# A change to a kernel

A Trainium2 kernel in raw Bass. Each change is traced through the code before it is run; then its result is given, and at the end why.

## The inputs

From the reference program:

~~~python
kernel_name = 'mk_conv_preact_d2_conv_nhwc384_r2_5b3025'
~~~

The reference program's inputs, by name, type and shape:

~~~text
x: float32 [16, 56, 56, 192]
L0_conv_A: float32 [192, 192]
L0_conv_Bm: float32 [192, 192]
L0_conv_Cm: float32 [192, 192]
L0_conv_ln1_w: float32 [192]
L0_conv_ln1_b: float32 [192]
L0_conv_ln2_w: float32 [192]
L0_conv_ln2_b: float32 [192]
L0_conv_W1: float32 [192, 768]
L0_conv_b1: float32 [768]
L0_conv_W2: float32 [768, 192]
L0_conv_b2: float32 [192]
L1_conv_qkv_w: float32 [576, 192]
L1_conv_qkv_b: float32 [576]
L1_conv_proj_w: float32 [192, 192]
L1_conv_proj_b: float32 [192]
L1_conv_rpb_table: float32 [169, 12]
~~~

## The kernel

This version passes the check below. Parts that the changes do not touch are left out, as marked.

~~~python
from contextlib import ExitStack
import numpy as np
import concourse.bass as bass
from concourse import mybir
fp32 = mybir.dt.float32
f32r = mybir.dt.float32r
ALU = mybir.AluOpType
ACT = mybir.ActivationFunctionType
AX = mybir.AxisListType
IMGS, SIDE, C = 16, 56, 192
WS = 7
CELLS = SIDE // WS
WINS = CELLS * CELLS
T = WS * WS
SHIFT = 3
GROUPS, CG = 32, C // 32
HID = 4 * C
HEADS, HD = 12, 16
# ... lines 19 to 24 stand in the diff
NTOK = TPC * P
FT = HID // P
STEPS = T * CHUNKS
GN_EPS = LN_EPS = 1e-5
UNITS = CELLS * IMGS
SLOT = 64
UP = CELLS // 2
CROW = CELLS + 2
def cell_tokens():
    return [(int(i < SHIFT), int(j < SHIFT), i, j) for i in range(WS) for j in range(WS)]
def upto(engine, semaphore, count):
    if isinstance(count, int) and count <= 0:
        return
    engine.wait_ge(semaphore, count)
def build(nc, x, A, Bm, Cm, ln1, ln2, W1, b1, W2, b2,
          qkvT, qkv_b, projT, proj_b, rpb, image_mean, identity, onehot, shift_mask, group_of, out):
    top = ExitStack()
    def sem(name):
        return top.enter_context(nc.semaphore(name))
    with top:
        x1_cells = nc.dram_tensor("x1_cells", [CROW, IMGS, CROW, T, C], fp32).ap()
        TH = P // GROUPS
        def keep(name, shape):
            return top.enter_context(nc.sbuf_tensor(name, shape, fp32))
        ident = keep("ident", [P, P])
        img_mean = keep("img_mean", [P, 2])
# ... lines 51 to 61 left out
        with ExitStack() as ctx:
            def sb(name, shape, dt=fp32, where=ctx):
                return where.enter_context(nc.sbuf_tensor(name, shape, dt))
            def ps(name, shape, where=ctx):
                return where.enter_context(nc.psum_tensor(name, shape, fp32))
# ... lines 67 to 76 left out
            with ExitStack() as pre:
# ... lines 78 to 100 left out
                block = pre.enter_context(nc.Block())
                @block.sync
# ... lines 103 to 107 left out
                @block.scalar
                def _(act):
                    for dst, src in ((ident[:, :], identity), (img_mean[:, :], image_mean),
# ... lines 111 to 121 left out
                @block.gpsimd
# ... lines 123 to 136 left out
                @block.vector
                def _(dve):
# ... lines 139 to 166 left out
                    dve.tensor_copy(hbias[0:CB, 1:2], ps_g[0:CB, 1:2])
# ... lines 168 to 181 left out
                    for a, tab in enumerate((R1, M1)):
                        last = dve.tensor_copy(tab[:, :, :].rearrange("p k (g e) -> p (k g) e", e=CG),
# ... lines 184 to 186 left out
                @block.tensor
                def _(pe):
                    pe.wait_ge(s_w, 16 * WEIGHT_LOADS)
                    rows = (P, CB)
# ... lines 191 to 206 left out
                    for a in range(2):
                        for h in range(2):
                            last = pe.matmul(ps_g[:, 256 * a + P * h:256 * a + P * (h + 1)],
                                             gwide[:, 4 * a + 2 * h:4 * a + 2 * h + 2, :].rearrange("p q w -> p (q w)"),
                                             ident[:, :], start=True, stop=True)
# ... lines 212 to 267 left out
            def there(n):
                return not isinstance(n, int) or 0 <= n < STEPS
            block = ctx.enter_context(nc.Block())
            @block.sync
            def _(sp):
                def slot(t, c):
                    n = CHUNKS * t + c
                    if there(n + 2):
                        upto(sp, s_res, n + 1)
# ... lines 277 to 279 left out
                    if there(n - 1):
# ... lines 281 to 285 left out
                        for q in range(2):
                            imgs = slice(2 * TPC * d + q, 2 * TPC * (d + 1), 2)
                            base = q * WINS
                            rows, cols = bass.ds(1 - a, CELLS), bass.ds(1 - b, CELLS)
                            row, col = bass.ds(CELLS + 1 - a, 1), bass.ds(CELLS + 1 - b, 1)
# ... lines 291 to 293 left out
                            parts += [(x1[d][base:base + CELLS, :, :],
                                       x1_cells[row, imgs, cols, bass.ds(u, 1), :]
                                       .rearrange("r k w t c -> (r w) k (t c)")),
                                      (x1[d][base:base + WINS:CELLS, :, :],
                                       x1_cells[rows, imgs, col, bass.ds(u, 1), :]
                                       .rearrange("r k w t c -> (r w) k (t c)")),
                                      (x1[d][base:base + 1, :, :],
                                       x1_cells[row, imgs, col, bass.ds(u, 1), :]
# ... lines 302 to 307 left out
            @block.scalar
            def _(act):
                act.wait_ge(s_init, 1)
                def upper_parts(hi, full):
                    act.activation(hi[:, 0, :], full[:, 0, :], ACT.Copy)
                    return act.activation(hi[0:CB, 1, :], full[0:CB, 1, :], ACT.Copy)
                def slot(t, c):
                    n = CHUNKS * t + c
                    if there(n + 1):
                        d = 1 - c
                        act.wait_ge(s_scan, n + 2)
                        upto(act, s_cm, n)
                        for k, rows in enumerate((P, CB)):
# ... lines 321 to 326 left out
                    if there(n):
                        for f in range(FT):
                            act.wait_ge(s_w1, FT * n + f + 1)
                            if f == 0:
                                upto(act, s_w2, n)
# ... lines 332 to 338 left out
                    if there(n + 2):
                        act.wait_ge(s_t1, n + 3)
                        upto(act, s_scan, n + 1)
                        upper_parts(xn_hi[c], ps_h).then_inc(s_xh, 1)
                slots(act, slot)
            @block.gpsimd
            def _(pool):
# ... lines 346 to 349 left out
                def slot(t, c):
                    n = CHUNKS * t + c
                    if there(n + 1):
                        d = 1 - c
                        pool.wait_ge(s_gs, n + 2)
                        upto(pool, s_x1, n)
# ... lines 356 to 369 left out
                    if there(n - 1):
                        d = 1 - c
                        pool.wait_ge(s_x1, n)
                        upto(pool, s_acc2, n - 1)
                        upto(pool, s_acc1, n - 1)
# ... lines 375 to 381 left out
            @block.vector
            def _(dve):
                def lower_parts(hi, lo, full, bias=None):
                    for k, rows, dst in ((0, P, lo[:, :]), (1, CB, hi[CB:P, 1, :])):
# ... lines 386 to 392 left out
                def x1_half(b, half, partial, count):
                    tiles = slice(2 * half, 2 * half + 2)
# ... lines 395 to 398 left out
                def slot(t, c):
                    n = CHUNKS * t + c
                    if there(n + 2):
                        dve.wait_ge(s_x[c], 16 * (t + 2))
                        upto(dve, s_t1, n + 1)
                        r = slice(TPC * c, TPC * (c + 1))
# ... lines 405 to 461 left out
                    if there(n + 1):
# ... lines 463 to 466 left out
                        upto(dve, s_t2, n + 1)
# ... lines 468 to 471 left out
                    if there(n):
                        dve.wait_ge(s_w2a, n + 1)
                        if not isinstance(n, int) or n >= 2:
# ... lines 475 to 478 left out
            @block.tensor
            def _(pe):
                pe.wait_ge(s_init, 1)
                def transposes(dst, src):
                    for k in range(TPC):
                        pe.transpose(dst[:, 0, P * k:P * (k + 1)], src[:, k, 0:P], ident[:, :])
                    for k in range(TPC):
                        last = pe.transpose(dst[0:CB, 1, P * k:P * (k + 1)], src[:, k, P:C], ident[:, :])
# ... lines 487 to 497 left out
                def slot(t, c):
                    n = CHUNKS * t + c
                    if there(n + 1):
                        d = 1 - c
                        pe.wait_ge(s_xl, n + 2)
                        upto(pe, s_hl, n)
                        for m, rows in enumerate((P, CB)):
                            cols = slice(P * m, P * m + rows)
# ... lines 506 to 509 left out
                    if there(n):
                        pe.wait_ge(s_y, n + 1)
                        upto(pe, s_gelu, FT * n)
# ... lines 513 to 516 left out
                    if there(n):
                        pe.wait_ge(s_yl, n + 1)
                        for f in range(FT):
                            if f >= 2:
                                pe.wait_ge(s_gelu, FT * n + f - 1)
                            terms = W_1.terms(y_hi, y_lo, slice(P * f, P * (f + 1)))
# ... lines 523 to 525 left out
                    if there(n + 1):
                        d = 1 - c
                        pe.wait_ge(s_hl, n + 2)
                        upto(pe, s_y, n + 1)
                        upto(pe, s_rsum, n + 1)
                        for k in range(TPC):
                            terms = W_C.terms(h_hi[d], h_lo[d], slice(0, C), lambda v: v[:, P * k:P * (k + 1)])
# ... lines 533 to 535 left out
                    if there(n + 2):
                        pe.wait_ge(s_xn, n + 3)
                        upto(pe, s_hl, n + 2)
                        transposes(ps_h, xn[c]).then_inc(s_t1, 1)
                    if there(n):
                        upto(pe, s_x1, n)
# ... lines 542 to 545 left out
        bias_tab = [[top.enter_context(nc.sbuf_tensor(f"bias_{r}{k}", [P, HEADS, T], fp32)) for k in range(2)]
                    for r in range(2)]
        with ExitStack() as ctx:
            def sb(name, shape, dt=fp32):
                return ctx.enter_context(nc.sbuf_tensor(name, shape, dt))
            def ps(name, shape):
                return ctx.enter_context(nc.psum_tensor(name, shape, fp32))
            NG = NT * GROUPS
            RPB = (2 * WS - 1) ** 2
            hot0, hot1 = sb("hot0", [P, T, T]), sb("hot1", [RPB - P, T, T])
            tab0, tab1 = sb("tab0", [P, HEADS]), sb("tab1", [RPB - P, HEADS])
            mask = sb("mask", [P, 4, T])
            pm2 = sb("pm2", [P, 2, NG])
            mean2, var2 = (sb(f"{w}2", [GROUPS, IMGS]) for w in ("mean", "var"))
            tab2 = sb("tab2", [GROUPS, 2, IMGS])
            groups = sb("groups", [GROUPS, C])
            shift2 = sb("shift2", [P, 2, IMGS])
            PARAMS = 7
            params = sb("params", [P, IMGS, PARAMS])
            base = sb("base", [P, HEADS, T])
            MB = 512 // HEADS
            s_l = sem("tables_loaded")
            s_v2, s_p2, s_m2 = sem("gn2_steps"), sem("gn2_rstd"), sem("gn2_sums")
            s_e2, s_sh2, s_q2 = sem("gn2_by_channel"), sem("gn2_shifts"), sem("gn2_shifts_projected")
            s_par = sem("unit_parameters_ready")
            s_b2 = sem("bias_gathered")
            NW = 2 * UP
            T2 = 2 * T
# ... lines 574 to 581 stand in the diff
            bqkv = sb("bqkv", [P, 5])
            pbb = sb("pbb", [P, C])
            xb = [sb(f"xb{b}", [P, UP, C]) for b in range(2)]
            par = [sb(f"par{b}", [P, PARAMS]) for b in range(2)]
            vb = [sb(f"vb{b}", [P, 2]) for b in range(2)]
            rs = [sb(f"rs{b}", [P, UP, C]) for b in range(2)]
            yo = [sb(f"yo{b}", [P, UP, C]) for b in range(2)]
            x_hi, x_lo = sb("x_hi", [P, 2, UW], f32r), sb("x_lo", [P, UW], f32r)
            Q = [sb(f"Q{b}", [P, 2, NW, SLOT]) for b in range(2)]
            K = sb("K", [P, 2, NW, T])
            Kp = [sb(f"Kp{b}", [P, 2, HB, NW, T]) for b in range(2)]
            V = sb("V", [P, UP, C])
            Vx = [sb(f"Vx{b}", [P, NW, 2 * HD * JP]) for b in range(2)]
            L = [sb(f"L{b}", [P, HEADS, T]) for b in range(UP)]
            E = [sb(f"E{b}", [P, HEADS, T]) for b in range(UP)]
            mx = [sb(f"mx{b}", [P, HEADS]) for b in range(UP)]
            sm = [sb(f"sm{b}", [P, HEADS]) for b in range(UP)]
            ri = [sb(f"ri{b}", [P, HEADS]) for b in range(UP)]
            PT = [sb(f"PT{b}", [P, JP, T2]) for b in range(2)]
            oT = [[sb(f"oT{b}{p}", [P, 2, T2]) for p in range(UP)] for b in range(2)]
            ps_s = ps("ps_s", [P, 2, 512])
            ps_t = ps("ps_t", [P, 2, 512])
            ps_v = ps("ps_v", [P, 512])
            OUT0, TURN, QK, VAL, OUT1 = 0, 1, 3, 6, 8
            banks = [ps(f"ps_w{b}", [P, 512]) for b in range(3)]
# ... lines 607 to 614 stand in the diff
                v = 2 * i + c + 1
                if not isinstance(v, int) or v >= 1:
                    engine.wait_ge(s_vx[c], 16 * V_SPREADS * (i + 1))
            s_w3, s_i3 = sem("attention_weights_loaded"), sem("attention_init")
            s_pad, s_tabs = sem("attention_pads_set"), sem("tables_done")
            s_xb = [sem(f"unit_loaded{b}") for b in range(2)]
            s_vb = sem("value_bias_kept")
            s_tx, s_xh, s_xl = sem("unit_transposed"), sem("unit_upper_parts"), sem("unit_lower_parts")
            s_ws3 = sem("attention_weights_upper_parts")
            s_qk, s_qkm, s_qb = sem("queries_keys_summed"), sem("queries_keys_masked"), sem("queries_b_masked")
            s_kp = [sem(f"keys_spread{b}") for b in range(2)]
            s_v, s_vc = sem("v_summed"), [sem(f"v_copied{half}") for half in range(2)]
            s_vx = [sem(f"v_spread{b}") for b in range(2)]
            s_sc, s_lg, s_mx = sem("scores_summed"), sem("logits"), sem("row_maxima")
            s_sub, s_sbp = sem("maxima_off_first_heads"), sem("maxima_off_last_heads")
            HS = HEADS // 2
            s_ex, s_sm, s_ri, s_nm = sem("exponentials"), sem("row_sums"), sem("row_reciprocals"), sem("probabilities")
            s_pt, s_ptc = sem("probs_transposed"), sem("probs_copied")
            s_pv, s_o = sem("values_summed"), sem("heads_ready")
            s_pj, s_yo = sem("projected"), sem("unit_out_ready")
            s_rs = sem("unit_residual")
            s_so = [sem(f"unit_stored{b}") for b in range(2)]
            LOADS = 1 + 1
            WEIGHT_LOADS3 = 5
            K_SPREADS = 2 * HB
            CHUNK_OF = (1, 2, 0)
            V_SPREADS = 2 * 2
            block = ctx.enter_context(nc.Block())
            def units(engine, slot):
                last_row = IMGS * (CELLS - 1)
                for u in range(-2, 4):
                    slot(u // 2, u % 2, 0)
                with engine.Fori(2, last_row // 2) as i:
                    slot(i, 0, 0)
                    slot(i, 1, 0)
                with engine.Fori(last_row // 2, UNITS // 2 - 1) as i:
                    slot(i, 0, 1)
                    slot(i, 1, 1)
                for u in (UNITS - 2, UNITS - 1, UNITS):
                    slot(u // 2, u % 2, 1)
            def is_unit(u):
# ... lines 656 to 663 stand in the diff
                                 (groups[:, :], group_of), (tab0[:, :], rpb[0:P]), (tab1[:, :], rpb[P:RPB]), (mask[:, :, :], shift_mask)):
                    sp.dma_start(dst, src).then_inc(s_l, 16)
                for dst, src in ((raw[:, :, :], qkvT.rearrange("(k p) n -> p k n", p=P)),
                                 (wp[:, 0, :], projT[0:P]), (wp[0:CB, 1, :], projT[P:C]),
                                 (bqkv[:, :], qkv_b),
                                 (pbb[:, :], proj_b.partition_broadcast(P))):
                    sp.dma_start(dst, src).then_inc(s_w3, 16)
                sp.wait_ge(s_par, 1)
                x1_rows = x1_cells.rearrange("r k w t c -> (r k) w t c")
                def load(i, c):
                    u = 2 * i + c
                    src = x1_rows[bass.ds(u + IMGS, 1), 1:1 + NW, :, :].rearrange("u (p w) t c -> (u w t) p c", w=2)
                    sp.dma_start(xb[c][0:T2, :, :], src).then_inc(s_xb[c], 16)
                    sp.dma_start(par[c][:, :], params[:, bass.ds(u % IMGS, 1), :].rearrange("p u s -> p (u s)"))\
                      .then_inc(s_xb[c], 16)
                def slot(i, c, r):
                    u = 2 * i + c
                    if is_unit(u + 2):
                        upto(sp, s_rs, u + 1)
                        upto(sp, s_vb, u + 1)
                        load(i + 1, c)
                    if is_unit(u + 1):
                        d = 1 - c
                        sp.wait_ge(s_qkm, 3 * (u + 1) + 1)
                        for k, count in ((1, CB), (0, P)):
                            if k == 0:
                                sp.wait_ge(s_qkm, 3 * (u + 1) + 2)
                            for e in range(HB):
                                rows = slice(e, count, HB)
                                sp.dma_start(Kp[d][rows, k, e, :, :], K[rows, k, :, :]).then_inc(s_kp[d], 16)
                        for half in range(2):
                            sp.wait_ge(s_vc[half], u + 2)
                        for w in range(2):
                            for e in range(2):
                                sp.dma_start(Vx[d][T * e:T * (e + 1), w:NW:2, JP * HD * e:JP * HD * (e + 1)],
                                             V[T * w:T * (w + 1), :, JP * HD * e:JP * HD * (e + 1)])\
                                  .then_inc(s_vx[d], 16)
                    if is_unit(u - 1):
                        d = 1 - c
                        sp.wait_ge(s_yo, 2 * u)
                        sp.dma_start(out[bass.ds(u - 1, 1), :, :, :, :].rearrange("u p w t c -> (u w t) p c"),
                                     yo[d][0:T2, :, :]).then_inc(s_so[d], 16)
# ... lines 706 to 708 left out
            @block.gpsimd
            def _(pool):
# ... lines 711 to 713 left out
                pool.memset(Q[0][:, :, :, :], 0.0)
                pool.memset(Kp[0][:, :, :, :, :], 0.0)
                for b in range(2):
                    for p in range(UP):
# ... lines 718 to 725 left out
                def norm(u, p):
                    k = UP * u + p
                    pool.wait_ge(s_ri, k + 1)
                    e = E[p][:, :, :]
                    pool.tensor_tensor(e, e, ri[p][:, :].unsqueeze(2).to_broadcast([P, HEADS, T]), ALU.mult)\
                        .then_inc(s_nm, 1)
                def less_max(u, p):
                    pool.wait_ge(s_mx, UP * u + p + 1)
                    l = L[p][:, HS:HEADS, :]
                    pool.tensor_tensor(l, l, mx[p][:, HS:HEADS].unsqueeze(2).to_broadcast([P, HEADS - HS, T]),
                                       ALU.subtract).then_inc(s_sbp, 1)
                def slot(i, c, r):
                    u = 2 * i + c
                    for p in range(UP):
                        pu, pp = (u, p - 1) if p else (u - 1, UP - 1)
                        if is_unit(pu):
                            norm(pu, pp)
                        if is_unit(u):
                            less_max(u, p)
                        if is_unit(u) and p == 0:
                            pool.wait_ge(s_xb[c], 16 * LOADS * (i + 1))
                            upto(pool, s_yo, 2 * (u - 1))
                            pool.tensor_tensor(rs[c][0:T2, :, :], xb[c][0:T2, :, :],
                                               pbb[0:T2, :].unsqueeze(1).to_broadcast([T2, UP, C]), ALU.add)\
                                .then_inc(s_rs, 1)
                        if is_unit(u + 1) and p == 3:
                            v, d = u + 1, 1 - c
                            pool.wait_ge(s_qkm, 3 * v + 3)
                            pool.wait_ge(s_qb, v + 1)
                            upto(pool, s_o, UP * (v - 1))
                            pool.tensor_tensor(vb[d][:, :], par[d][:, 5:7], bqkv[:, 3:5], ALU.add).then_inc(s_vb, 1)
                units(pool, slot)
            @block.scalar
            def _(act):
# ... lines 760 to 765 left out
                def upper(i, c, h):
                    v, d, rows = 2 * i + c + 1, 1 - c, slice(0, CB if h else P)
                    act.wait_ge(s_tx, 2 * v + h + 1)
                    if h == 0:
                        upto(act, s_v, 2 * v)
                    act.activation(x_hi[rows, h, :], ps_w(TURN + h)[rows, 0:UW], ACT.Copy,
                                   scale=par[d][rows, h:h + 1]).then_inc(s_xh, 1)
                def evacuated(i, c, step):
                    v, d, m = 2 * i + c + 1, 1 - c, CHUNK_OF[step]
                    full = ps_w(QK + step)[:, 0:UW].rearrange("p (w t) -> p w t", t=T)
                    act.wait_ge(s_qk, 3 * v + step + 1)
                    if m == 0:
                        upto(act, s_sc, UP * (v - 1))
                        last = act.activation(Q[d][:, 0, :, 0:T], full, ACT.Identity, bias=par[d][:, 2:3])
                    else:
                        rows, k = (CB, 1) if m == 1 else (P, 0)
                        if m == 1 and (not isinstance(v, int) or v >= 1):
                            act.wait_ge(s_kp[1 - d], 16 * K_SPREADS * (i + 1))
                        last = act.activation(K[0:rows, k, :, :], full[0:rows], ACT.Identity,
                                              bias=par[d][0:rows, 2 + m:3 + m])
                    last.then_inc(s_qkm, 1)
                def slot(i, c, r):
                    u = 2 * i + c
                    nxt = is_unit(u + 1)
                    for p in range(UP):
                        pu, pp = (u, p - 1) if p else (u - 1, UP - 1)
                        if is_unit(pu):
                            k = UP * u + p - 1
                            act.wait_ge(s_sub, k + 1)
                            act.wait_ge(s_sbp, k + 1)
                            upto(act, s_pt, k - 3)
                            act.activation(E[pp][:, :, :], L[pp][:, :, :], ACT.Exp).then_inc(s_ex, 1)
                        if nxt and p == 2:
                            evacuated(i, c, 1)
                        lu, lc, lp = lagged(u, c, p)
                        k = UP * u + p - 2
# ... lines 802 to 809 stand in the diff
                        if nxt and p == 2:
                            evacuated(i, c, 2)
                        if nxt and p == 3:
                            act.wait_ge(s_v, 2 * (u + 1) + 2)
                            copied(act, i, c)
                            act.activation(V[0:T2, 2:4, :], v_sum(1), ACT.Copy).then_inc(s_vc[1], 1)
                        if nxt and p == 0:
                            upper(i, c, 0)
                        if is_unit(lu):
                            act.wait_ge(s_pv, k + 1)
                            upto(act, s_pj, 2 * (lu - 1))
                            act.wait_ge(s_vb, lu + 1)
                            for h, rows in enumerate((P, CB)):
                                last = act.activation(oT[lc][lp][0:rows, h, :], ps_v[0:rows, h * T2:(h + 1) * T2],
                                                      ACT.Identity, bias=vb[lc][0:rows, h:h + 1])
                            last.then_inc(s_o, 1)
                        if nxt and p == 0:
                            upper(i, c, 1)
                units(act, slot)
            @block.vector
            def _(dve):
                done = [0]
                def link(ins):
                    done[0] += 1
                    ins.then_inc(s_v2, 1)
                    dve.wait_ge(s_v2, done[0])
# ... lines 836 to 852 left out
                for h, rows in enumerate((P, CB)):
# ... lines 854 to 857 left out
                for k in range(5):
                    rows, dst = CB if k == 4 else P, params[:, :, 2 + k]
# ... lines 860 to 866 left out
                dve.memset(Q[1][:, :, :, :], 0.0)
                dve.memset(Kp[1][:, :, :, :, :], 0.0)
                dve.memset(wp[CB:P, 1, :], 0.0)
                for b in range(2):
                    last = dve.memset(Vx[b][:, :, :], 0.0)
                last.then_inc(s_i3, 1)
                dve.wait_ge(s_b2, 1)
                for w in range(2):
                    for b in range(2):
                        m0, m1 = MB * b, min(MB * (b + 1), T)
                        last = dve.tensor_copy(base[SLOT * w:SLOT * w + T, :, m0:m1],
                                               ps_b[0:T, b, 0:(m1 - m0) * HEADS].rearrange("p (m h) -> p h m", h=HEADS))
                link(last)
                for r in range(2):
                    for k in range(2):
                        last = dve.tensor_tensor(bias_tab[r][k][:, :, :], base[:, :, :],
                                                 mask[:, 2 * r + k, :].unsqueeze(1).to_broadcast([P, HEADS, T]), ALU.add)
# ... lines 884 to 886 left out
                def lower(i, c, h):
                    v, rows = 2 * i + c + 1, slice(0, CB if h else P)
                    dve.wait_ge(s_xh, 2 * v + h + 1)
                    dst = x_lo[:, :] if h == 0 else x_hi[CB:P, 1, :]
                    dve.scalar_tensor_tensor(out=dst, in0=ps_w(TURN + h)[rows, 0:UW], scalar=par[1 - c][rows, h:h + 1],
                                             in1=x_hi[rows, h, :], op0=ALU.mult, op1=ALU.subtract).then_inc(s_xl, 1)
                def queries_b(i, c):
                    v = 2 * i + c + 1
                    full = ps_w(QK)[:, 0:UW].rearrange("p (w t) -> p w t", t=T)
                    dve.wait_ge(s_qk, 3 * v + 1)
                    upto(dve, s_sc, UP * (v - 1))
                    dve.tensor_scalar(Q[1 - c][0:CB, 1, :, 0:T], full[CB:P], par[1 - c][CB:P, 3:4], None,
                                      ALU.add).then_inc(s_qb, 1)
                def finish(i, c, half):
                    v, d = 2 * i + c - 1, 1 - c
                    dve.wait_ge(s_pj, 2 * v + half + 1)
                    if half == 0:
                        dve.wait_ge(s_rs, v + 1)
                        upto(dve, s_so[d], 16 * (i if c else i - 1))
                    ab = slice(2 * half, 2 * half + 2)
                    full = ps_w(OUT1 if half else OUT0)[0:T2, 0:2 * C].rearrange("p (a c) -> p a c", a=2)
                    dve.tensor_tensor(yo[d][0:T2, ab, :], full, rs[d][0:T2, ab, :], ALU.add).then_inc(s_yo, 1)
                def slot(i, c, r):
                    u = 2 * i + c
                    nxt = is_unit(u + 1)
                    for p in range(UP):
                        k = UP * u + p
# ... lines 914 to 922 stand in the diff
                        if is_unit(pu):
                            dve.wait_ge(s_ex, k)
                            dve.tensor_reduce(sm[pp][:, :], E[pp][:, :, :], AX.X, ALU.add).then_inc(s_sm, 1)
                            dve.wait_ge(s_sm, k)
                            dve.reciprocal(ri[pp][:, :], sm[pp][:, :]).then_inc(s_ri, 1)
                        if is_unit(u):
                            dve.wait_ge(s_mx, k + 1)
                            l = L[p][:, 0:HS, :]
                            dve.tensor_tensor(l, l, mx[p][:, 0:HS].unsqueeze(2).to_broadcast([P, HS, T]),
                                              ALU.subtract).then_inc(s_sub, 1)
                        if is_unit(u - 1) and p == 0:
                            finish(i, c, 0)
                        if nxt and p == 0:
                            lower(i, c, 0)
                            lower(i, c, 1)
                        if nxt and p == 1:
                            queries_b(i, c)
                        if nxt and p == 2:
                            dve.wait_ge(s_v, 2 * (u + 1) + 1)
                            copied(dve, i, c)
                            dve.tensor_copy(V[0:T2, 0:2, :], v_sum(0)).then_inc(s_vc[0], 1)
                        if is_unit(u - 1) and p == 3:
                            finish(i, c, 1)
                units(dve, slot)
            @block.tensor
            def _(pe):
# ... lines 949 to 952 left out
                                         pm2[:, a, GROUPS * k:GROUPS * (k + 1)], img_mean[:, :], start=True, stop=True)
                last.then_inc(s_m2, 1)
                pe.wait_ge(s_l, 16 * 6)
                pe.wait_ge(s_v2, 6)
                for h, rows in enumerate((P, CB)):
                    last = pe.matmul(ps_e[0:rows, 2 * IMGS * h:2 * IMGS * (h + 1)], groups[:, P * h:P * h + rows],
                                     tab2[:, :, :].rearrange("g a i -> g (a i)"), start=True, stop=True)
                last.then_inc(s_e2, 1)
                pe.wait_ge(s_w3, 16 * WEIGHT_LOADS3)
                pe.wait_ge(s_sh2, 1)
                for k in range(3 + JP):
                    if k < 3:
                        rows, col, pick = slice(0, P), IMGS * k, slice(P * k, P * (k + 1))
                    else:
                        row, j = 2 * HD * ((k - 3) % PA), k - 3
                        rows, col, pick = slice(row, row + 2 * HD), IMGS * (3 + j // PA), slice(2 * C + j, 3 * C, JP)
                    for h, count in enumerate((P, CB)):
                        last = pe.matmul(ps_q[rows, col:col + IMGS], raw[0:count, h, pick], shift2[0:count, h, :],
                                         start=(h == 0), stop=(h == 1))
                last.then_inc(s_q2, 1)
                for m in range(T):
                    dst = ps_b[0:T, m // MB, (m % MB) * HEADS:(m % MB + 1) * HEADS]
                    pe.matmul(dst, hot0[:, m, :], tab0[:, :], start=True, stop=False)
                    last = pe.matmul(dst, hot1[:, m, :], tab1[:, :], start=False, stop=True)
                last.then_inc(s_b2, 1)
                pe.wait_ge(s_w3, 16 * WEIGHT_LOADS3)
# ... lines 979 to 984 stand in the diff
                        pe.wait_ge(s_xb[d], 16 * LOADS * (i + c + 1))
                        upto(pe, s_vc[1], v)
                    else:
                        if isinstance(v, int):
                            upto(pe, s_yo, 2 * (v - 2))
                    rows = CB if h else P
                    for p in range(UP):
                        last = pe.transpose(ps_w(TURN + h)[0:rows, T2 * p:T2 * (p + 1)],
                                            xb[d][0:T2, p, P * h:P * h + rows], ident[0:T2, 0:T2])
                    last.then_inc(s_tx, 1)
                def project(i, c, step):
                    v, m = 2 * i + c + 1, CHUNK_OF[step]
                    if step == 0:
                        pe.wait_ge(s_xl, 2 * v + 2)
                        upto(pe, s_yo, 2 * (v - 2) + 1)
                    terms = W_QKV.terms(x_hi, x_lo, slice(P * m, P * (m + 1)))
                    for k, (w, x) in enumerate(terms):
                        last = pe.matmul(ps_w(QK + step)[:, 0:UW], w, x, start=(k == 0), stop=(k == len(terms) - 1))
                    last.then_inc(s_qk, 1)
                def values(i, c, half):
                    v = 2 * i + c + 1
                    pe.wait_ge(s_qkm, 3 * v + half + 1)
                    if half == 0:
                        pe.wait_ge(s_qb, v + 1)
                    for a in range(2):
                        p = 2 * half + a
                        terms = W_QKV.terms(x_hi, x_lo, slice(2 * C, 3 * C), lambda t: t[:, T2 * p:T2 * (p + 1)])
                        for k, (w, x) in enumerate(terms):
                            last = pe.matmul(ps_w(VAL + half)[0:T2, C * a:C * (a + 1)], x, w,
                                             start=(k == 0), stop=(k == len(terms) - 1))
                    last.then_inc(s_v, 1)
                def mix(i, c, half):
                    v, d = 2 * i + c - 1, 1 - c
                    pe.wait_ge(s_o, UP * v + 2 * half + 2)
                    if not is_unit(v + 2):
                        pe.wait_ge(s_vc[0], UNITS)
                        pe.wait_ge(s_yo, 2 * v)
                    elif half == 0:
                        pe.wait_ge(s_vc[0], v + 2)
                    else:
                        pe.wait_ge(s_qkm, 3 * (v + 2) + 3)
                    for a in range(2):
                        p = 2 * half + a
                        for k in range(2):
                            last = pe.matmul(ps_w(OUT1 if half else OUT0)[0:T2, C * a:C * (a + 1)],
                                             oT[d][p][:, k, :], wp[:, k, :], start=(k == 0), stop=(k == 1))
                    last.then_inc(s_pj, 1)
                def slot(i, c, r):
                    u = 2 * i + c
                    v = u + 1
# ... lines 1035 to 1059 stand in the diff
                            if p == 1:
                                project(i, c, 0)
                            if p == 2:
# ... lines 1063 to 1078 stand in the diff
                            if lp == 0:
                                pe.wait_ge(s_vx[lc], 16 * V_SPREADS * (i + 1))
# ... lines 1081 to 1098 stand in the diff
def by_window(a):
    a = np.asarray(a).reshape(NT, 2, CELLS, WS, CELLS, WS, C)
    return np.ascontiguousarray(a.transpose(0, 1, 2, 4, 3, 5, 6).reshape(NT, P, T, C))
def by_column(*vectors, rows):
    return np.ascontiguousarray(np.stack([np.asarray(v).reshape(-1, rows).T for v in vectors], 2))
def from_units(a):
    tok = np.array(cell_tokens())
    row = (WS * (np.arange(CELLS)[:, None] + tok[:, 0]) + tok[:, 2]) % SIDE
    col = (WS * (np.arange(CELLS)[:, None] + tok[:, 1]) + tok[:, 3]) % SIDE
    a = np.asarray(a).reshape(CELLS, IMGS, CELLS, T, C)
    y = np.empty((IMGS, SIDE, SIDE, C), a.dtype)
    y[np.arange(IMGS)[None, :, None, None], row[:, None, None, :], col[None, None, :, :]] = a
    return y
def shape_constants():
    f = np.float32
    part = np.arange(P)
    image_mean = (part[:, None] // WINS == np.arange(2)).astype(f) / WINS
    tok = np.array(cell_tokens())
    yi = WS * tok[:, 0] + tok[:, 2] - SHIFT
    xi = WS * tok[:, 1] + tok[:, 3] - SHIFT
    rel = (yi[:, None] - yi[None, :] + WS - 1) * (2 * WS - 1) + xi[:, None] - xi[None, :] + WS - 1
    onehot = np.zeros(((2 * WS - 1) ** 2, T, T), f)
    onehot[rel.T, np.arange(T)[:, None], np.arange(T)[None, :]] = 1
    mask = np.zeros((P, 2, 2, T), f)
    for r in range(2):
        for k in range(2):
            for w in range(2):
                apart = np.zeros((T, T), bool)
                if r:
                    apart |= tok[:, None, 0] != tok[None, :, 0]
                if k and w:
                    apart |= tok[:, None, 1] != tok[None, :, 1]
                mask[SLOT * w:SLOT * w + T, r, k] = np.where(apart, -100.0, 0.0)
    group_of = (np.arange(C)[None, :] // CG == np.arange(GROUPS)[:, None]).astype(f)
    return {"image_mean": image_mean, "group_of": group_of, "identity": np.eye(P, dtype=f),
            "onehot": onehot, "shift_mask": mask.reshape(P, 4, T)}
def kernel(**inputs):
    import concourse.bacc as bacc
    from concourse.bass_utils import run_bass_kernel_spmd
    def plain(name):
        return np.ascontiguousarray(inputs[name])
    arrays = {"x": by_window(inputs["x"])}
    twice = np.r_[0:C, P:C]
    for name in ("W2", "b2"):
        arrays[name] = plain("L0_conv_" + name)
    for name in ("A", "Bm", "Cm", "W1"):
        arrays[name] = np.ascontiguousarray(np.asarray(inputs["L0_conv_" + name])[twice])
# ... lines 1146 to 1154 stand in the diff
    biases = np.r_[columns[0:2 * C], 2 * C:3 * C, 2 * C + P:3 * C]
# ... lines 1156 to 1162 stand in the diff
    out = nc.dram_tensor("out", (UNITS, UP, 2, T, C), fp32, kind="ExternalOutput").ap()
    build(nc, **args, out=out)
    r = run_bass_kernel_spmd(nc, [{"in_" + n: a for n, a in arrays.items()}], core_ids=[0])
    return from_units(r.results[0]["out"])
~~~

## The check

Each version is built for the chip and then run in the instruction-level simulator with its race detector on. The run must end, and the outputs must be finite and agree with the reference within bounds. A version can fail by a data race, a semaphore race, a deadlock, NaN or inf, wrong values, a read of memory that it has not written, or a refusal by the build. The simulator fills memory that was never written with NaN and refuses most reads of bytes that still belong to an earlier tile.

## Change 1, to the kernel above

~~~diff
--- before.py
+++ after.py
@@ -19,6 +19,7 @@
 P = 128
 CB = C - P
 JP = HEADS // 2
+PAIR_AT = (0, 4, 2, 1, 5, 3)
 NT = IMGS // 2
 TPC = 4
 CHUNKS = NT // TPC
@@ -574,8 +575,8 @@
             UW = UP * T2
             PA = P // (2 * HD)
             JB = JP // 2
-            HB = HEADS // 3
-            QB = 256
+            HB = 2
+            SB = HEADS // 2 * T
             W_QKV = Split(ctx, "wqkv", 3 * C)
             raw = sb("raw_qkv", [P, 2, 3 * C])
             wp = sb("wp", [P, 2, C])
@@ -607,8 +608,8 @@
             def ps_w(task):
                 return banks[task % 3]
             ps_m, ps_b, ps_e, ps_q = banks[0], ps_s, banks[1], banks[2]
-            def s_block(b):
-                return ps_s[:, :, :].rearrange("p a (b n) -> p (a b) n", n=QB)[:, b, 0:HB * T]
+            def s_pair(j):
+                return ps_s[:, 2 * j // JP, T2 * (j % (JP // 2)):T2 * (j % (JP // 2) + 1)]
             def v_sum(half):
                 return ps_w(VAL + half)[0:T2, 0:2 * C].rearrange("p (a c) -> p a c", a=2)
             def copied(engine, i, c):
@@ -656,8 +657,8 @@
                 return not isinstance(u, int) or 0 <= u < UNITS
             def lagged(u, c, p):
                 return (u, c, p - 2) if p >= 2 else (u - 1, 1 - c, p + 2)
-            def key_block(b):
-                return (64 * (b // 2), b % 2)
+            def pair_rows(g):
+                return slice(2 * HD * (g % PA), 2 * HD * (g % PA + 1)), g // PA
             @block.sync
             def _(sp):
                 for dst, src in ((hot0[:, :, :], onehot[0:P]), (hot1[:, :, :], onehot[P:RPB]),
@@ -802,8 +803,8 @@
                         if is_unit(lu):
                             act.wait_ge(s_pt, k + 1)
                             upto(act, s_pv, k - 1)
-                            act.activation(PT[lp % 2][0:T2, :, :].rearrange("p (a b) (w t) -> p a (b w) t", a=2, w=2),
-                                           ps_t[0:T2, :, 0:JB * P].rearrange("p a (n t) -> p a n t", t=SLOT)[:, :, :, 0:T],
+                            act.activation(PT[lp % 2][0:T2, :, :].rearrange("p j (w t) -> p w j t", w=2),
+                                           ps_t[0:T2, :, 0:JP * SLOT].rearrange("p w (j t) -> p w j t", t=SLOT)[:, :, :, 0:T],
                                            ACT.Copy).then_inc(s_ptc, 1)
                         if nxt and p == 1:
                             evacuated(i, c, 0)
@@ -914,9 +915,9 @@
                         pu, pp = (u, p - 1) if p else (u - 1, UP - 1)
                         if is_unit(u):
                             dve.wait_ge(s_sc, k + 1)
-                            tab = bias_tab[r][p // (UP - 1)][:, :, :].rearrange("p (a h) m -> p a (h m)", a=3)
-                            dve.scalar_tensor_tensor(out=L[p][:, :, :].rearrange("p (a h) m -> p a (h m)", a=3),
-                                                     in0=s_block(slice(0, 3)), scalar=HD ** -0.5,
+                            tab = bias_tab[r][p // (UP - 1)][:, :, :].rearrange("p (a h) m -> p a (h m)", a=2)
+                            dve.scalar_tensor_tensor(out=L[p][:, :, :].rearrange("p (a h) m -> p a (h m)", a=2),
+                                                     in0=ps_s[:, :, 0:SB], scalar=HD ** -0.5,
                                                      in1=tab, op0=ALU.mult, op1=ALU.add).then_inc(s_lg, 1)
                             dve.wait_ge(s_lg, k + 1)
                             dve.tensor_reduce(mx[p][:, :], L[p][:, :, :], AX.X, ALU.max).then_inc(s_mx, 1)
@@ -979,6 +980,13 @@
                 pe.wait_ge(s_i3, 1)
                 pe.wait_ge(s_tabs, 1)
                 pe.wait_ge(s_pad, 2)
+                def scores(c, p, places):
+                    for j in places:
+                        rows, chunk = pair_rows(PAIR_AT[j])
+                        for w in range(2):
+                            last = pe.matmul(s_pair(j)[SLOT * w:SLOT * (w + 1)], Q[c][rows, chunk, 2 * p + w, :],
+                                             Kp[c][rows, chunk, :, 2 * p + w, :], start=True, stop=True)
+                    return last
                 def turn(i, c, h):
                     v, d = 2 * i + c + 1, 1 - c
                     if h == 0:
@@ -1035,25 +1043,14 @@
                     nxt = is_unit(v)
                     for p in range(UP):
                         lu, lc, lp = lagged(u, c, p)
+                        between = is_unit(u - 1) if p == 0 else nxt
                         if is_unit(u):
-                            k = UP * u + p
-                            if isinstance(u, int):
-                                upto(pe, s_lg, k)
-                            for w, b in ((0, 0), (0, 2), (1, 0), (1, 2), (0, 1), (1, 1)):
-                                row, chunk = key_block(b)
-                                rows = slice(row, row + HB * HD)
-                                last = pe.matmul(s_block(b)[SLOT * w:SLOT * (w + 1)], Q[c][rows, chunk, 2 * p + w, :],
-                                                 Kp[c][rows, chunk, :, 2 * p + w, :], start=True, stop=True)
-                            last.then_inc(s_sc, 1)
-                        if is_unit(lu):
-                            k = UP * u + p - 2
-                            pe.wait_ge(s_nm, k + 1)
-                            upto(pe, s_ptc, k)
-                            for j in range(JP):
-                                last = pe.transpose(ps_t[0:T2, j // JB, P * (j % JB):P * (j % JB + 1)],
-                                                    E[lp][:, 2 * j:2 * j + 2, :].rearrange("p h m -> p (h m)"),
-                                                    ident[:, :])
-                            last.then_inc(s_pt, 1)
+                            if p == 0:
+                                pe.wait_ge(s_qkm, 3 * u + 3)
+                                pe.wait_ge(s_qb, u + 1)
+                                pe.wait_ge(s_kp[c], 16 * K_SPREADS * (i + 1))
+                            upto(pe, s_lg, UP * u + p)
+                            scores(c, p, (0, 3, 1, 4))
                         if is_unit(u - 1) and p == 0:
                             mix(i, c, 0)
                         if nxt:
@@ -1063,16 +1060,29 @@
                                 project(i, c, 2)
                             if p == 3:
                                 values(i, c, 1)
+                        if is_unit(lu):
+                            pe.wait_ge(s_nm, UP * u + p - 1)
+                            upto(pe, s_ptc, UP * u + p - 2)
+                        if is_unit(u) and between:
+                            scores(c, p, (2, 5)).then_inc(s_sc, 1)
+                        if is_unit(lu):
+                            for j in range(JP):
+                                for w in range(2):
+                                    rows = slice(SLOT * w, SLOT * (w + 1))
+                                    last = pe.transpose(ps_t[0:T2, w, SLOT * j:SLOT * (j + 1)],
+                                                        E[lp][rows, 2 * j:2 * j + 2, :].rearrange("p h m -> p (h m)"),
+                                                        ident[rows, rows])
+                            last.then_inc(s_pt, 1)
                         if nxt and p == 0:
                             turn(i, c, 0)
+                        if is_unit(u) and not between:
+                            scores(c, p, (2, 5)).then_inc(s_sc, 1)
                         if nxt and p == 1:
                             project(i, c, 1)
                         if nxt and p == 2:
                             values(i, c, 0)
                         if is_unit(lu):
                             k = UP * u + p - 2
-                            if is_unit(u):
-                                pe.wait_ge(s_lg, UP * u + p + 1)
                             if p == 0 and nxt:
                                 upto(pe, s_yo, 2 * (u - 1))
                             pe.wait_ge(s_ptc, k + 1)
@@ -1081,18 +1091,15 @@
                             upto(pe, s_o, k)
                             for w in range(2):
                                 for j in range(JP):
-                                    row, col = 2 * HD * (j % PA), T2 * (j // PA) + T * w
+                                    g = PAIR_AT[j]
+                                    row, col = 2 * HD * (g % PA), T2 * (g // PA) + T * w
                                     last = pe.matmul(ps_v[row:row + 2 * HD, col:col + T],
-                                                     Vx[lc][0:T2, 2 * lp + w, j:2 * HD * JP:JP],
+                                                     Vx[lc][0:T2, 2 * lp + w, g:2 * HD * JP:JP],
                                                      PT[lp % 2][0:T2, j, T * w:T * (w + 1)],
                                                      start=True, stop=True)
                             last.then_inc(s_pv, 1)
                         if nxt and p == 0:
                             turn(i, c, 1)
-                        if nxt and p == 3:
-                            pe.wait_ge(s_qkm, 3 * (u + 1) + 3)
-                            pe.wait_ge(s_qb, u + 2)
-                            pe.wait_ge(s_kp[1 - c], 16 * K_SPREADS * (i + c + 1))
                         if is_unit(u - 1) and p == 3:
                             mix(i, c, 1)
                 units(pe, slot)
@@ -1146,9 +1153,8 @@
     for name in ("ln1", "ln2"):
         arrays[name] = by_column(*(np.asarray(inputs[f"L0_conv_{name}_{k}"])[twice] for k in "wb"), rows=P)
     arrays["b1"] = by_column(inputs["L0_conv_b1"], rows=P)[:, :, 0]
-    def by_dimension(block):
-        return CB * block + np.array([HD * e + d for d in range(HD) for e in range(CB // HD)])
-    first, second = np.r_[by_dimension(0), by_dimension(2)], by_dimension(1)
+    by_dimension = np.array([2 * HD * g + HD * e + d for g in range(JP) for d in range(HD) for e in range(2)])
+    first, second = by_dimension[0:P], by_dimension[P:C]
     by_parity = np.array([HD * (2 * j + e) + d for e in range(2) for d in range(HD) for j in range(JP)])
     columns = np.r_[first, C + second, second, C + first, 2 * C + by_parity]
     arrays["qkvT"] = np.ascontiguousarray(np.asarray(inputs["L1_conv_qkv_w"]).T[twice][:, columns])
@@ -1156,7 +1162,7 @@
     arrays["qkv_b"] = by_column(np.asarray(inputs["L1_conv_qkv_b"])[biases], rows=P)[:, :, 0]
     arrays["projT"] = np.ascontiguousarray(np.asarray(inputs["L1_conv_proj_w"]).T)
     arrays["proj_b"] = plain("L1_conv_proj_b")
-    arrays["rpb"] = plain("L1_conv_rpb_table")
+    arrays["rpb"] = np.ascontiguousarray(plain("L1_conv_rpb_table")[:, [2 * g + e for g in PAIR_AT for e in range(2)]])
     arrays.update(shape_constants())
     nc = bacc.Bacc("TRN2", target_bir_lowering=False, num_devices=1)
     args = {n: nc.dram_tensor("in_" + n, a.shape, fp32, kind="ExternalInput").ap() for n, a in arrays.items()}
~~~

### Trace

Step 1. The diff, in order.
- `PAIR_AT = (0, 4, 2, 1, 5, 3)` maps score place j to head pair g.
- `HB` goes from 4 to 2, so Kp becomes [128, 2, 2, 8, 49]. `QB` goes and `SB = 294` arrives.
- `s_block` becomes `s_pair(j)`: bank `2*j//6` of ps_s, columns 98*(j%3).
- `key_block` becomes `pair_rows(g)`: 32 rows and a chunk.
- ACT's copy from ps_t to PT gets a new layout. DVE's logits read `ps_s[:, :, 0:SB]`.
- PE gets a `scores` helper, and scores split into places (0,3,1,4) and (2,5). Transposes split by window. The `s_qkm`/`s_qb`/`s_kp` waits move to p == 0 of the unit's own slot. The `s_lg` wait before the value matmuls goes.
- Value matmuls use g. On the host, the qkv columns and rpb columns are permuted.

Step 2. Do the shapes fit? j = 0,1,2 lands in bank 0 at 0, 98, 196 and j = 3,4,5 in bank 1 likewise, ending at 294 of 512. Each matmul has K = 32, M = SLOT = 64, and N = 2*49 = 98 from `Kp[c][rows, chunk, :, 2 * p + w, :]`. Windows w = 0,1 fill partitions 0-63 and 64-127. DVE therefore reads [128,2,294] with every element written, one PSUM input, and L viewed as "(a h)" with a = 2: 6*49 = 294. All shapes agree.

Step 3. Is the head arithmetic right? `by_dimension` lists g, d, e, so row 32g + 2d + e holds dimension d of head 2g+e. The first 128 are groups 0-3, the last 64 groups 4-5. `pair_rows(4)` gives rows 0-31 of chunk 1, and 5 gives 32-63, matching `g // PA` with PA = 4. The key spread `rows = slice(e, count, HB)` takes every second row, hence all rows of parity e, into Kp's block e; the other parity stays zero from the memsets. Output columns (e, m) are then heads 2g and 2g+1. L's head 2j+e is head 2*PAIR_AT[j]+e, and rpb is permuted by `[2 * g + e for g in PAIR_AT for e in range(2)]`. The chunk order `first, C + second, second, C + first` keeps lengths 128, 64, 64, 128, as evacuation expects.

Step 4. Values: PT place j meets `g:2*HD*JP:JP` of Vx. `by_parity` puts head 2g+e, dimension d at e*96 + 6d + g, so a stride of 6 from g gives (e, d). Output row 32*(g%4) and column 98*(g//4)+49w leave heads in natural order for projT, which is unpermuted. Consistent.

Step 5. Transposes: the input is E[64 rows, 98], the identity `ident[rows, rows]` starts on the same partition, and the output is [98, 64] at columns 64j of bank w. The last column is 384, within 512. ACT reads `"p w (j t) -> p w j t"`, [98,2,6,49], into PT viewed "p w j t". The shapes are equal with three free dimensions, and every byte read was written.

Step 6. Do different row tiles write one bank together? The Trainium skill's PSUM page says two TensorE writes from different row tiles into one bank × quadrant collide. Rows by place: j0 0, j1 0, j2 64 in bank 0; j3 32, j4 32, j5 96 in bank 1. The first group (0,3,1,4) keeps bank 0 on row tile 0 and bank 1 on row tile 32. Places 2 and 5 change the tile in each bank, so something must separate them.
- p = 0, u ≥ 1: `mix(i, c, 0)` runs between, K = 128.
- p = 1,2,3 with nxt: project 0, project 2 and values 1 run between, on 128 rows.
- u = 0, p = 0: `between` is false, so scores follow `turn(i, c, 0)`, K = 98.
- u = UNITS-1, p = 1..3: scores follow twelve K = 64 transposes, which cover rows 0-63 and 64-127.

MATMULs start and finish in program order, and the separators occupy the earlier rows, so the pairs do not meet. Place 2 of one p and place 0 of the next are parted by `upto(pe, s_lg, UP * u + p)`. For the transposes, w = 0 is always bank 0 with tile 0, and w = 1 bank 1 with tile 64: separate banks.

Step 7. Does removing `pe.wait_ge(s_lg, UP * u + p + 1)` expose ps_s? The next writer of ps_s is `scores` at the next p, after the unconditional `upto` with that same count. For dynamic u it is now emitted too. Value matmuls write ps_v, guarded by `upto(pe, s_o, k)`. The ps_w banks have their own waits: turn on `s_vc[1]` and `s_yo`, project on `s_xl` and `s_yo`, values on `s_qkm` and `s_qb`, mix on `s_vc[0]`, `s_qkm` or `s_yo`. The dynamic turn 1 leans on `upto(pe, s_yo, 2 * (u - 1))`, which remains before it.

Step 8. Moved waits: unit u = 2i+c waits `s_qkm` 3u+3, `s_qb` u+1 and `s_kp[c]` 16*4*(i+1). K_SPREADS = 2*HB = 4, and the SP loop issues 2*2 spreads. At u = 0: 3, 1, 64. At u = 5: 18, 6, 192. Kp[d] is rewritten after `s_qkm` 3(u+1)+1, which follows project 0 in slot u, behind every score of unit u-1. Q is guarded by `s_sc`, whose increment sits on place 5, the last.

Step 9. Can the new order deadlock? Scores (2,5) at (u,p) now sit behind `s_nm` 4u+p-1, the probabilities two places back. DVE finishes that row's reciprocal in its iteration (u,p-1), after `s_sc` of (u,p-1), already issued; GpSimd normalises at the head of its (u,p-1). Project 0 at p = 1 waits on `s_xl`, from slot p = 0, needing turns 0 and 1 already issued and ACT's `s_pv` from p = 0. Values 1 at p = 3 waits on `s_qkm` 3v+2, evacuated at ACT's p = 2 after project 1, issued at p = 1. mix 0 at p = 0 needs `s_o` 4(u-1)+2, from ACT's p = 2,3 of the previous slot. GpSimd's p = 3 tail waits on `s_qkm` 3v+3, from project 2 at p = 2, and on `s_o` 4u, from p = 1. Every producer lies earlier.

Step 10. Ends: at u = UNITS, scores are skipped and transposes of (UNITS-1, 2) and (UNITS-1, 3) still run at p = 0,1, with counts 4u-1 and 4u. ps_t reuse waits `s_ptc` UP*u+p-2, and PT reuse `s_pv` k-1. These balance.

Step 11. Operands: start partitions 0/32/64/96 with K = 32, and outputs at 0 or 64 with M = 64, are positions the TensorE page allows. Lines using `QB` or `s_block` are not visible among the left-out ones.

Step 12. No fault was followed to a failure. The riskiest access is place 2 (row 64) in place 1's bank; `between = is_unit(u - 1) if p == 0 else nxt` with the two placements closes it. The remaining doubt is the last unit, where only transposes separate them. The forecast is a pass.

Verdict before the run: it passes the check (chance of passing: 82 in 100).

### Result

The version failed with a data race.

~~~text
PsumBankConflict: PSUM bank conflict (core 0): PE WRITE(ps_s) and the earlier PE WRITE(ps_s) both use PSUM bank 0, partitions 0-31, and nothing orders them: the earlier instruction is PE instruction #13338 and engine PE is only synchronized with PE instructions through #13333. PSUM collision: two Tensor Engine matmuls from different row tiles (stationary operands at SBUF partitions 0 and 64, tiling mode 32x64) write the same PSUM bank quadrant (partitions 0-63 and 0-63) without ordering. The PE array runs different row tiles of one tiling mode concurrently; on trn2 this is NRT error 1004 (PSUM_COLLISION) at 4 or more fp32 columns per matmul and silently wrong sums at 1-2 columns.
Prior Instruction I-5737 :  PE Matmult out=[dt.float32@ps_s_set+98:[[1024, 64], [1, 98]]] in=[dt.float32@Kp0_set+784:[[1568, 32], [392, 2], [1, 49]], dt.float32@Q0_set+512:[[1024, 32], [1, 64]]] start_tensor_calc=True stop_tensor_calc=True tile_size=(32, 64) tile_position=(0, 0) 
Current Instruction I-5747 :  PE Matmult out=[dt.float32@ps_s_set+196:[[1024, 64], [1, 98]]] in=[dt.float32@Kp0_set+100352:[[1568, 32], [392, 2], [1, 49]], dt.float32@Q0_set+65536:[[1024, 32], [1, 64]]] start_tensor_calc=True stop_tensor_calc=True tile_size=(32, 64) tile_position=(64, 0) 
~~~

## Trying a fix

Both instructions are PE writes into bank 0 of `ps_s`. The earlier one, `ps_s_set+98` with Kp0 offset 784, is place 1 (pair 4, chunk 1, rows 0-31). The current one, `ps_s_set+196` with Kp0 offset 100352 = 64 * 1568, is place 2 (pair 2, row 64). Both use c = 0 and window 0. At u = 0, p = 0, `between` is false, so only `turn(i, c, 0)` stands between the two `scores` calls. Its waits and transposes do not wait for place 1, so step 6 took queue order for synchronization. Places 4 and 5 repeat this in bank 1 with rows 32 and 96, and no other placement waits for its own first group either. The split of one bank over two row tiles set it off. A repair that keeps the change's layout must make PE observe the first group's completion before either second group. A semaphore covers every placement without another bank.

~~~diff
--- before.py
+++ after.py
@@ -628,4 +628,5 @@
             s_vx = [sem(f"v_spread{b}") for b in range(2)]
             s_sc, s_lg, s_mx = sem("scores_summed"), sem("logits"), sem("row_maxima")
+            s_sf = sem("first_scores_summed")
             s_sub, s_sbp = sem("maxima_off_first_heads"), sem("maxima_off_last_heads")
             HS = HEADS // 2
@@ -1051,5 +1052,5 @@
                                 pe.wait_ge(s_kp[c], 16 * K_SPREADS * (i + 1))
                             upto(pe, s_lg, UP * u + p)
-                            scores(c, p, (0, 3, 1, 4))
+                            scores(c, p, (0, 3, 1, 4)).then_inc(s_sf, 1)
                         if is_unit(u - 1) and p == 0:
                             mix(i, c, 0)
@@ -1065,4 +1066,5 @@
                             upto(pe, s_ptc, UP * u + p - 2)
                         if is_unit(u) and between:
+                            pe.wait_ge(s_sf, UP * u + p + 1)
                             scores(c, p, (2, 5)).then_inc(s_sc, 1)
                         if is_unit(lu):
@@ -1077,4 +1079,5 @@
                             turn(i, c, 0)
                         if is_unit(u) and not between:
+                            pe.wait_ge(s_sf, UP * u + p + 1)
                             scores(c, p, (2, 5)).then_inc(s_sc, 1)
                         if nxt and p == 1:
~~~

Each first group raises `s_sf` once, on place 4's last matmul, and matmuls complete in program order. The wait for `UP * u + p + 1` therefore covers places 0, 3, 1 and 4 before places 2 and 5, including the first and last unit. The increment is always issued earlier on PE, so no deadlock arises, and `s_lg` already parts successive p. One more semaphore is small against the 256 on the core, of which some are reserved. The remaining risk is a fault elsewhere in the change that this early stop hid. Chance of passing: 82 in 100.

The patched version passed the check.

The run confirms that waiting on `s_sf` at both second groups clears the report; neither wait was tested alone, and the patched version was not run on a chip. The patch cures the fault and keeps the change's layout. It gives up the overlap of places 2 and 5 with the first group's completion. The u = 0 in the cause is inferred from the instruction ids, since the message prints no u.

## Why change 1 failed

The deciding rule is on the Trainium skill's PSUM page: different row tiles must not write one bank × quadrant at once, and software has to synchronise them. Before the change, bank 0 took from the score matmuls only stationary operands starting at row 0 and bank 1 only those starting at row 64. The check did not take the transposes of `turn(i, c, 0)` between the two groups for such synchronisation. Whether a chip would collide with that work in between was not run.

The trace in hindsight. Step 6 went wrong. It found the exact pairs and cited the row-tile rule, then closed with "MATMULs start and finish in program order, and the separators occupy the earlier rows, so the pairs do not meet." In-order start and finish does not exclude overlap: the TensorE page has matmuls of different row groups starting about 4 ns apart and running together. That the separators, with K = 128, 98 or 64, make a fence was assumed, while the PSUM page asks software for synchronisation.

The printed code showed the lack: `scores(c, p, (0, 3, 1, 4))` increments nothing, and no wait before `scores(c, p, (2, 5))` can depend on those matmuls. Step 12 named the right access but wrongly said that `between` and the two placements close it. It placed its doubt on the last unit, while the reported site is likely the first. Step 6 also named the like pair in bank 1, places 4 and 5, which the patched version's waits cover.

To carry over. When a change puts matmuls of one tiling mode with stationary operands at different row starts into one PSUM bank quadrant, look for a completion increment and a wait, or an explicit drain, between them. Program order alone does not keep one matmul from overlapping the next, and the check did not take the PE work in between for a fence.
